# A change to a kernel

A Trainium2 kernel in Tile for eight cores. Each change is traced through the code before it is run; then its result is given, and at the end why.

## The inputs

From the reference program:

~~~python
kernel_name = 'mk_audio_tower_d1_tok_audfeat512_r4_81dd2d'
~~~

The reference program's inputs, by name, type and shape, before any split over the cores:

~~~text
x: bfloat16 [32, 125, 24]
L0_tok_W: bfloat16 [128, 120]
L0_tok_b: bfloat16 [128]
L0_tok_gamma: bfloat16 [128]
L0_tok_beta: bfloat16 [128]
L0_attn_Wq: bfloat16 [128, 128]
L0_attn_bq: bfloat16 [128]
L0_attn_Wk: bfloat16 [128, 128]
L0_attn_bk: bfloat16 [128]
L0_attn_Wv: bfloat16 [128, 128]
L0_attn_bv: bfloat16 [128]
L0_attn_Wo: bfloat16 [128, 128]
L0_attn_bo: bfloat16 [128]
L0_ffn_gate_w: bfloat16 [16, 128]
L0_ffn_re_w1: bfloat16 [16, 128, 512]
L0_ffn_re_b1: bfloat16 [16, 512]
L0_ffn_re_w2: bfloat16 [16, 512, 128]
L0_ffn_re_b2: bfloat16 [16, 128]
L0_ffn_se_w1: bfloat16 [2, 128, 512]
L0_ffn_se_b1: bfloat16 [2, 512]
L0_ffn_se_w2: bfloat16 [2, 512, 128]
L0_ffn_se_b2: bfloat16 [2, 128]
~~~

## The kernel

This version passes the check below. Lines that stand in the diff are not repeated here, as marked.

~~~python
# ... lines 1 to 3 stand in the diff
import concourse.tile as tile
from concourse import mybir
BF = mybir.dt.bfloat16
F32 = mybir.dt.float32
ACTF = mybir.ActivationFunctionType
# ... lines 9 to 14 stand in the diff
    return {"x": (("core_a", "core_b", "hbm"), None, None)}
# ... lines 16 to 79 stand in the diff
            nc.sync.dma_start(
                out=w1b[:, s : s + n, :],
                in_=bass.AP(s1.tensor, lo * H * F + 127 * F, [[0, 127], [H * F, n], [1, F]]),
            )
            nc.sync.dma_start(out=w1p[127:128, s : s + n, :], in_=ins[f"L0_ffn_{pre}_b1"][lo:hi, :].rearrange("(o e) f -> o e f", o=1))
            nc.sync.dma_start(
# ... lines 86 to 373 stand in the diff
~~~

## The check

Each version is built for the chip and then run in the instruction-level simulator with its race detector on. The run must end, and the outputs must be finite and agree with the reference within bounds. A version can fail by a data race, a semaphore race, a deadlock, NaN or inf, wrong values, a read of memory that it has not written, or a refusal by the build. The simulator fills memory that was never written with NaN and refuses most reads of bytes that still belong to an earlier tile. Tile gives a tile its slot at its first write; tiles of one tag take their slots in the order in which the code first writes them, while other ready work may be reordered; a deadlock over slots is found when the kernel is built.

## Change 1, to the kernel above

~~~diff
--- before.py
+++ after.py
@@ -1,3 +1,4 @@
+import contextlib
 import ml_dtypes
 import numpy as np
 import concourse.bass as bass
@@ -9,6 +10,7 @@
 OP = mybir.AluOpType
 AX = mybir.AxisListType
 T, NB, NT, H, F, E, SH = 121, 4, 484, 128, 512, 16, 2
+PN = 2 * T
 NE = E + SH
 ALL8 = [list(range(8))]
 def input_shard_spec():
@@ -16,64 +18,61 @@
 def _consts():
     p = np.arange(128)
     ident = np.eye(128, dtype=np.float32)
-    blk = (p[:, None] // 16 == p[None, :] // 16).astype(np.float32)
     cols = np.zeros((128, 8), np.float32)
     cols[:, 0] = (p // 16) % 2 == 0
     cols[:, 1] = (p // 16) % 2 == 1
-    cols[:, 2] = -((p % 32 == 16) | (p % 32 == 17)).astype(np.float32)
-    cols[:, 3] = -((p % 32 == 0) | (p % 32 == 1)).astype(np.float32)
-    cols[:, 4] = 1e-6
-    cols[:, 5] = -1.0
-    cols[:, 6] = -0.5
-    cols[:, 7] = np.e
-    f = np.concatenate([cols, ident], 1)
-    b = np.concatenate([ident, blk], 1).astype(ml_dtypes.bfloat16)
-    return f, b
+    cols[:, 2] = -(p % 32 == 16).astype(np.float32)
+    cols[:, 3] = -(p % 32 == 0).astype(np.float32)
+    cols[:, 4] = p == 127
+    cols[:, 5] = -0.5 * (p != 127)
+    a = np.concatenate([ident, cols], 1).astype(ml_dtypes.bfloat16)
+    blk = (p[:, None] // 16 == p[None, :] // 16).astype(np.float32)
+    cen = ident - 1.0 / 128
+    cen0 = cen.copy()
+    cen0[:, 127] = 0.0
+    mean = np.full((128, 128), 1.0 / 128, np.float32)
+    b = np.concatenate([blk, cen, cen0, mean], 1).astype(ml_dtypes.bfloat16)
+    return a, b
 def kernel(tc, ins, outs):
     nc = tc.nc
     V, S, G, PE = nc.vector, nc.scalar, nc.gpsimd, nc.tensor
     out = outs[0]
-    cf_np, cb_np = _consts()
-    cf_d = nc.inline_tensor(cf_np, name="cf_tab")
+    ca_np, cb_np = _consts()
+    ca_d = nc.inline_tensor(ca_np, name="ca_tab")
     cb_d = nc.inline_tensor(cb_np, name="cb_tab")
-    import contextlib
     with contextlib.ExitStack() as st:
         cp = st.enter_context(tc.sbuf_pool(name="const", bufs=1))
         wp = st.enter_context(tc.sbuf_pool(name="weights", bufs=1))
         fr = cp.tile([T, NB, 120], BF, name="fr")
-        x = ins["x"]
-        xa = x[:, :, :]
-        nc.sync.dma_start(out=fr[:], in_=bass.AP(xa.tensor, 0, [[24, T], [3000, NB], [1, 120]]))
-        cb = cp.tile([128, 256], BF, name="cb")
-        nc.scalar.dma_start(out=cb[:], in_=cb_d[:, :])
-        cf = cp.tile([128, 136], F32, name="cf")
-        nc.sync.dma_start(out=cf[:], in_=cf_d[:, :])
-        idb, blk = cb[:, 0:128], cb[:, 128:256]
-        idf = cf[:, 8:136]
-        me, mo, ce, co, eps6 = (cf[:, i : i + 1] for i in range(5))
-        neg1, negh, ecol = (cf[:, i : i + 1] for i in (5, 6, 7))
+        nc.sync.dma_start(out=fr[:], in_=bass.AP(ins["x"][:, :, :].tensor, 0, [[24, T], [3000, NB], [1, 120]]))
+        ca = cp.tile([128, 136], BF, name="ca")
+        nc.scalar.dma_start(out=ca[:], in_=ca_d[:, :])
+        idb = ca[:, 0:128]
         wc = cp.tile([128, 120], BF, name="wc")
-        nc.scalar.dma_start(out=wc[:], in_=ins["L0_tok_W"][:, :])
+        nc.sync.dma_start(out=wc[:], in_=ins["L0_tok_W"][:, :])
         vecs = cp.tile([128, 8], BF, name="vecs")
-        for i, k in enumerate(("L0_tok_b", "L0_tok_gamma", "L0_tok_beta", "L0_attn_bq", "L0_attn_bk", "L0_attn_bv")):
-            (nc.sync if i % 2 else nc.scalar).dma_start(out=vecs[:, i : i + 1], in_=ins[k][:].rearrange("(p o) -> p o", o=1))
+        def ldvec(eng, i, k):
+            eng.dma_start(out=vecs[:, i : i + 1], in_=ins[k][:].rearrange("(p o) -> p o", o=1))
+        ldvec(nc.scalar, 0, "L0_tok_b")
+        S.preload_act_table_set("natural_log_exp_and_others")
+        for i, k in enumerate(("L0_tok_gamma", "L0_tok_beta", "L0_attn_bq", "L0_attn_bk", "L0_attn_bv", "L0_attn_bo")):
+            ldvec(G, i + 1, k)
+        cb = cp.tile([128, 512], BF, name="cb")
+        nc.sync.dma_start(out=cb[:], in_=cb_d[:, :])
+        blk, cen, cen0, onem = (cb[:, 128 * i : 128 * i + 128] for i in range(4))
         wa = cp.tile([128, 4, 128], BF, name="wa")
         for i, k in enumerate("qkvo"):
-            (nc.sync if i % 2 else nc.scalar).dma_start(out=wa[:, i, :], in_=ins["L0_attn_W" + k][:, :])
-        bo_row = cp.tile([1, 128], BF, name="bo_row")
-        nc.sync.dma_start(out=bo_row[:], in_=ins["L0_attn_bo"][:].rearrange("(o p) -> o p", o=1))
+            nc.sync.dma_start(out=wa[:, i, :], in_=ins["L0_attn_W" + k][:, :])
         gw = cp.tile([16, 128], BF, name="gw")
         nc.sync.dma_start(out=gw[:], in_=ins["L0_ffn_gate_w"][:, :])
-        b2 = cp.tile([128, 128], BF, name="b2")
-        G.memset(b2[:], 0.0)
-        nc.sync.dma_start(out=b2[0:16, :], in_=ins["L0_ffn_re_b2"][:, :])
-        nc.sync.dma_start(out=b2[16:18, :], in_=ins["L0_ffn_se_b2"][:, :])
         w1 = wp.tile([128, NE, F], BF, name="w1")
         w1b = wp.tile([127, NE, F], BF, name="w1b")
         w1p = wp.tile([128, NE, F], BF, name="w1p")
         w2 = wp.tile([128, NE, 4, H], BF, name="w2")
         groups = [("se", 0, 2, 0), ("re", 0, 4, 2), ("re", 4, 8, 6), ("re", 8, 12, 10), ("re", 12, 16, 14)]
-        for pre, lo, hi, s in groups:
+        b2 = cp.tile([128, 128], BF, name="b2")
+        V.memset(b2[:], 0.0)
+        def load_group(pre, lo, hi, s):
             n = hi - lo
             s1 = ins[f"L0_ffn_{pre}_w1"][lo:hi]
             nc.sync.dma_start(out=w1[:, s : s + n, :], in_=s1.rearrange("e p f -> p e f"))
@@ -86,288 +85,348 @@
                 out=w2[:, s : s + n, :, :],
                 in_=ins[f"L0_ffn_{pre}_w2"][lo:hi].rearrange("e (p c) h -> p e c h", c=4),
             )
-        vf = cp.tile([128, 8], F32, name="vf")
-        V.tensor_copy(vf[:, 0:6], vecs[:, 0:6])
-        cb_, cg_, cbe_, bq_, bk_ = (vf[:, i : i + 1] for i in range(5))
+        load_group(*groups[0])
+        eps = cp.tile([128, 2], F32, name="eps")
+        V.memset(eps[:, 0:1], 1e-5)
+        V.memset(eps[:, 1:2], 1e-6)
+        eps5, eps6 = eps[:, 0:1], eps[:, 1:2]
         PT = cp.tile([128, NB, 8, 128], BF, name="PT")
+        V.memset(PT[:, :, :, T:128], 0.0)
         NM = cp.tile([T, NB, 256], BF, name="NM")
-        G.memset(NM[:], 0.0)
-        G.memset(PT[:, :, :, T:128], 0.0)
+        V.memset(NM[:], 0.0)
         vaug = cp.tile([T, NB, 8, 17], BF, name="vaug")
-        G.memset(vaug[:], 1.0)
+        V.memset(vaug[:], 1.0)
         W18 = cp.tile([T, 4, 128], BF, name="W18")
-        G.memset(W18[:], 0.0)
-        G.memset(W18[:, :, 16:18], 0.5)
-        x2 = cp.tile([T, 4, 128], F32, name="x2")
-        G.memset(x2[:, :, 127:128], 1.0)
+        V.memset(W18[:], 0.0)
+        V.memset(W18[:, :, 16:18], 0.5)
         gbuf = [cp.tile([128, 4, 492], BF, name=f"gb{i}") for i in range(3)]
         for g in gbuf:
-            G.memset(g[:, :, NT:492], 0.0)
-        dummy = cp.tile([128, 1], F32, name="dummy")
-        G.memset(dummy[:], 0.0)
-        S.preload_act_table_set('natural_log_exp_and_others')
-        ones1 = cp.tile([1, 128], BF, name="ones1")
-        G.memset(ones1[:], 1.0)
-        gwf = cp.tile([16, 128], F32, name="gwf")
-        G.tensor_copy(gwf[:], gw[:])
-        G.tensor_scalar(gwf[:, 0:127], gwf[:, 0:127], gwf[:, 127:128], None, OP.subtract)
-        G.memset(gwf[:, 127:128], 0.0)
-        ps = st.enter_context(contextlib.ExitStack())
-        pa = ps.enter_context(tc.psum_pool(name="psA", bufs=2))
+            V.memset(g[:, :, NT:492], 0.0)
+        wTs = cp.tile([128, 4, 128], BF, name="wTs")
+        V.memset(wTs[:], 0.0)
+        res = cp.tile([128, 2, 2 * H], BF, name="res")
+        V.memset(res[:], 0.0)
+        p2 = st.enter_context(tc.psum_pool(name="psL2", bufs=2))
+        pa = st.enter_context(tc.psum_pool(name="psA", bufs=2))
+        ps = contextlib.ExitStack()
         pb = ps.enter_context(tc.psum_pool(name="psB", bufs=1))
         def mm(o, l, r, start=True, stop=True):
             PE.matmul(o, l, r, start=start, stop=stop)
-        wps = pa.tile([128, 8, 128], BF, tag="m", name="wps")
-        PE.transpose(wps[0:120, 0, :], wc[:], idb)
-        fps = pa.tile([128, NB, 128], BF, tag="m", name="fps")
-        for b in range(NB):
-            PE.transpose(fps[0:120, b, 0:T], fr[:, b, :], idb[0:T, 0:T])
+        hv = [slice(PN * i, PN * i + PN) for i in range(2)]
+        wps = pb.tile([128, 128], BF, tag="s0", name="wps")
+        h = cp.tile([128, NT], F32, name="h")
+        st6 = cp.tile([128, 2, 6], F32, name="st6")
+        fT = cp.tile([120, NB, T], BF, name="fT")
         wcT = cp.tile([120, 128], BF, name="wcT")
-        V.tensor_copy(wcT[:], wps[0:120, 0, :])
-        fT = cp.tile([120, NB, T], BF, name="fT")
-        V.tensor_copy(fT[:], fps[0:120, :, 0:T])
-        hps = pa.tile([128, NT], F32, tag="m", name="hps")
-        mm(hps[:], wcT[:], fT[:].rearrange("p b t -> p (b t)"))
-        h = cp.tile([128, NT], F32, name="h")
-        S.activation(h[:], hps[:], ACTF.Relu, bias=cb_)
-        st6 = cp.tile([128, 6], F32, name="st6")
-        V.bn_stats(st6[:], h[:])
-        stall = cp.tile([128, 8, 6], F32, name="stall")
+        vf = cp.tile([128, 8], F32, name="vf")
+        fps = [pb.tile([128, 2, 128], BF, tag=f"s{q + 1}", name="fps") for q in range(2)]
+        for b in range(2):
+            PE.transpose(fps[0][0:120, b, 0:T], fr[:, b, :], idb[0:T, 0:T])
+        PE.transpose(wps[0:120, :], wc[:], idb)
+        for b in range(2):
+            PE.transpose(fps[1][0:120, b, 0:T], fr[:, 2 + b, :], idb[0:T, 0:T])
+        V.tensor_copy(fT[:, 0:2, :], fps[0][0:120, :, 0:T])
+        V.tensor_copy(wcT[:], wps[0:120, :])
+        V.tensor_copy(fT[:, 2:4, :], fps[1][0:120, :, 0:T])
+        V.tensor_copy(vf[:, 0:1], vecs[:, 0:1])
+        for q in range(2):
+            hps = pa.tile([128, PN], F32, tag="m", name="hps")
+            mm(hps[:], wcT[:], fT[:, 2 * q : 2 * q + 2, :].rearrange("p b t -> p (b t)"))
+            S.activation(h[:, hv[q]], hps[:], ACTF.Relu, bias=vf[:, 0:1])
+            V.bn_stats(st6[:, q, :], h[:, hv[q]])
+        stall = cp.tile([128, 8, 12], F32, name="stall")
         with tc.collective(replica_groups=ALL8, shared_outs=[stall[:]], sems=1) as cc:
             (recv,) = cc.sems
-            inc = cc.remote_dma_broadcast_einops(stall[:], st6[:], remote_sem=recv, repeat="R p f -> S p R f")
+            inc = cc.remote_dma_broadcast_einops(stall[:], st6[:].rearrange("p q s -> p (q s)"), remote_sem=recv, repeat="R p f -> S p R f")
             cc.wait_inc(recv, inc, acquire=[stall[:]])
-        wTps = pa.tile([128, 8, 128], BF, tag="m", name="wTps")
+        for g in groups[1:]:
+            load_group(*g)
+        nc.sync.dma_start(out=b2[0:16, :], in_=ins["L0_ffn_re_b2"][:, :])
+        nc.sync.dma_start(out=b2[16:18, :], in_=ins["L0_ffn_se_b2"][:, :])
+        cf = cp.tile([128, 8], F32, name="cf")
+        V.tensor_copy(cf[:], ca[:, 128:136])
+        me, mo, ce, co, e127, lsc = (cf[:, i : i + 1] for i in range(6))
+        V.tensor_copy(vf[:, 1:7], vecs[:, 1:7])
+        cg_, cbe_, bq_, bk_, _, bo_ = (vf[:, i : i + 1] for i in range(1, 7))
+        idf = cp.tile([128, 128], F32, name="idf")
+        V.tensor_copy(idf[:], idb)
+        wT = cp.tile([128, 4, 128], BF, name="wT")
+        wTps = pb.tile([128, 4, 128], BF, tag="s3", name="wTps")
         for i in range(4):
             PE.transpose(wTps[:, i, :], wa[:, i, :], idb)
-        wT = cp.tile([128, 4, 128], BF, name="wT")
-        V.tensor_copy(wT[:], wTps[:, 0:4, :])
-        gps = pa.tile([128, 16], F32, tag="m", name="gps")
+        S.activation(wT[:], wTps[:], ACTF.Copy)
+        gwf = cp.tile([16, 128], F32, name="gwf")
+        gm = cp.tile([16, 2], F32, name="gm")
+        V.tensor_reduce(gm[:, 0:1], gw[:], AX.X, OP.add)
+        V.tensor_scalar(gm[:, 1:2], gm[:, 0:1], 1.0 / 128, None, OP.mult)
+        V.tensor_scalar(gwf[:], gw[:], gm[:, 1:2], None, OP.subtract)
+        gps = pb.tile([128, 16], F32, tag="s0", name="gps")
         PE.transpose(gps[:], gwf[:], idf[0:16, 0:16])
         gwT = cp.tile([128, 16], F32, name="gwT")
         V.tensor_copy(gwT[:], gps[:])
-        bvb = cp.tile([128, 128], BF, name="bvb")
-        V.tensor_copy(bvb[:], vecs[:, 5:6].to_broadcast([128, 128]))
-        bops = pa.tile([128, 128], F32, tag="m", name="bops")
-        mm(bops[:], bvb[:], wT[:, 3, :], True, False)
-        mm(bops[:], ones1[:], bo_row[:], False, True)
-        bo_bc = cp.tile([T, 128], F32, name="bo_bc")
-        V.tensor_copy(bo_bc[:], bops[0:T, :])
+        bops = pb.tile([128, 1], F32, tag="s1", name="bops")
+        mm(bops[:], wT[:, 3, :], vecs[:, 5:6])
+        bop = cp.tile([128, 1], F32, name="bop")
+        V.tensor_tensor(bop[:], bops[:], bo_, OP.add)
+        V.tensor_scalar(w2[:, 0:2, :, :], w2[:, 0:2, :, :], 0.5, None, OP.mult)
         mv = cp.tile([128, 2], F32, name="mv")
         V.bn_aggr(mv[:], stall[:].rearrange("p r s -> p (r s)"))
-        AB = cp.tile([128, 4], F32, name="AB")
-        G.tensor_scalar(AB[:, 2:3], mv[:, 1:2], 1e-5, None, OP.add)
-        G.tensor_tensor(AB[:, 3:4], AB[:, 2:3], negh, OP.pow)
+        AB = cp.tile([128, 8], F32, name="AB")
+        S.activation(AB[:, 2:3], mv[:, 1:2], ACTF.Ln, bias=eps5)
+        S.activation(AB[:, 3:4], AB[:, 2:3], ACTF.Exp, scale=-0.5)
         V.tensor_tensor(AB[:, 0:1], AB[:, 3:4], cg_, OP.mult)
         V.scalar_tensor_tensor(AB[:, 1:2], mv[:, 0:1], AB[:, 0:1], cbe_, OP.mult, OP.subtract)
-        y = cp.tile([128, NT], F32, name="y")
-        V.tensor_scalar(y[:], h[:], AB[:, 0:1], AB[:, 1:2], OP.mult, OP.subtract)
-        yps = pa.tile([128, 4, 128], F32, tag="m", name="yps")
-        yv = y[:].rearrange("c (p j) -> c j p", j=4)
-        for j in range(4):
-            PE.transpose(yps[0:T, j, :], yv[:, j, :], idf)
-        def layernorm(src_of, dst_of, nm):
-            sx = cp.tile([T, 4, 6], F32, name=f"sx{nm}")
-            mvx = cp.tile([T, 4, 2], F32, name=f"mvx{nm}")
-            rs = cp.tile([T, 4], F32, name=f"rs{nm}")
-            for j in range(4):
-                V.bn_stats(sx[:, j, :], src_of(j))
-                V.bn_aggr(mvx[:, j, :], sx[:, j, :])
-            G.tensor_scalar(rs[:], mvx[:, :, 1], 1e-5, None, OP.add)
-            G.tensor_tensor(rs[:], rs[:], negh[0:T, :].to_broadcast([T, 4]), OP.pow)
-            for j in range(4):
-                d, s = dst_of(j)
-                V.tensor_scalar(d, s, mvx[:, j, 0:1], rs[:, j : j + 1], OP.subtract, OP.mult)
-        a_tok = cp.tile([T, 4, 128], BF, name="a_tok")
-        layernorm(lambda j: yps[0:T, j, :], lambda j: (a_tok[:, j, :], yps[0:T, j, :]), "1")
-        ytok = cp.tile([T, 4, 128], F32, name="ytok")
-        S.activation(ytok[:], yps[0:T, :, :], ACTF.Copy)
-        G.tensor_tensor(ytok[:], ytok[:], bo_bc[:].unsqueeze(1).to_broadcast([T, 4, 128]), OP.add)
-        aps = pa.tile([128, 4, 128], BF, tag="m", name="aps")
-        for j in range(4):
-            PE.transpose(aps[:, j, 0:T], a_tok[:, j, :], idb[0:T, 0:T])
+        def norm(src, p, nm, row127):
+            yc = pb.tile([128, PN], F32, tag=f"s{2 * p}", name="yc")
+            mm(yc[:], cen, src)
+            sq = cp.tile([128, PN], BF, name=f"sq{nm}{p}")
+            S.activation(sq[:], yc[:], ACTF.Square)
+            if row127:
+                y0 = pa.tile([128, PN], F32, tag="m", name="y0")
+                mm(y0[:], cen0, src)
+            else:
+                y0 = yc
+            vp = pb.tile([128, PN], F32, tag=f"s{2 * p + 1}", name="vp")
+            mm(vp[:], onem, sq[:])
+            lv = cp.tile([128, PN], F32, name=f"lv{nm}{p}")
+            S.activation(lv[:], vp[:], ACTF.Ln, bias=eps5)
+            rs = cp.tile([128, PN], F32, name=f"rs{nm}{p}")
+            S.activation(rs[:], lv[:], ACTF.Exp, scale=lsc if row127 else -0.5)
+            return y0, rs
+        yb = cp.tile([128, NT], BF, name="yb")
         aT = cp.tile([128, NT], BF, name="aT")
-        V.tensor_copy(aT[:].rearrange("c (p j) -> c j p", j=4), aps[:, :, 0:T])
-        kps = pa.tile([128, NT], F32, tag="m", name="kps")
-        mm(kps[:], wT[:, 1, :], aT[:])
-        qps = pa.tile([128, NT], F32, tag="m", name="qps")
-        mm(qps[:], wT[:, 0, :], aT[:])
+        for p in range(2):
+            V.tensor_scalar(yb[:, hv[p]], h[:, hv[p]], AB[:, 0:1], AB[:, 1:2], OP.mult, OP.subtract)
+        for p in range(2):
+            y0, rs = norm(yb[:, hv[p]], p, "a", False)
+            V.tensor_tensor(aT[:, hv[p]], y0[:], rs[:], OP.mult)
+        V.tensor_tensor(AB[:, 4:5], bop[:], AB[:, 1:2], OP.subtract)
+        yres = cp.tile([128, NT], F32, name="yres")
         kT = cp.tile([128, NT], BF, name="kT")
-        V.tensor_scalar(kT[:], kps[:], bk_, 0.0, OP.add, OP.max)
         qT = cp.tile([128, NT], BF, name="qT")
-        S.activation(qT[:], qps[:], ACTF.Relu, bias=bq_)
-        ksps = pa.tile([128, NT], F32, tag="m", name="ksps")
-        mm(ksps[:], blk, kT[:])
         ks = cp.tile([128, NT], F32, name="ks")
-        S.activation(ks[:], ksps[:], ACTF.Ln, bias=eps6)
         kr = cp.tile([128, NT], BF, name="kr")
-        S.activation(kr[:], ks[:], ACTF.Exp, scale=-1.0)
-        vps = pa.tile([128, NB, 128], F32, tag="m", name="vps")
-        for b in range(NB):
-            mm(vps[0:T, b, :], aT[:, b * T : (b + 1) * T], wT[:, 2, :])
-        S.activation(vaug[:, :, :, 0:16], vps[0:T, :, :].rearrange("p b (h d) -> p b h d", d=16), ACTF.Copy)
+        qh = cp.tile([128, NT], BF, name="qh")
         km = [cp.tile([128, NT], BF, name=f"km{i}") for i in range(2)]
-        for i, (m, c) in enumerate(((me, ce), (mo, co))):
-            V.tensor_scalar(km[i][:], kT[:], m, c, OP.mult, OP.add)
-        qh = cp.tile([128, NT], BF, name="qh")
-        V.tensor_tensor(qh[:], qT[:], kr[:], OP.mult)
         qm = [cp.tile([128, NT], BF, name=f"qm{i}") for i in range(2)]
-        for i, m in enumerate((me, mo)):
-            V.tensor_scalar(qm[i][:], qh[:], m, None, OP.mult)
         qa = [cp.tile([128, NT], BF, name=f"qa{i}") for i in range(2)]
         otok = cp.tile([T, NB, 128], BF, name="otok")
-        mx = cp.tile([T, 2, 2, 2, 4], F32, name="mx")
         orec = cp.tile([T, NB, 8], F32, name="orec")
-        for bp in range(2):
+        oT = cp.tile([128, NT], BF, name="oT")
+        h2 = cp.tile([128, NT], F32, name="h2")
+        h2b = cp.tile([128, NT], BF, name="h2b")
+        xT = cp.tile([128, NT], BF, name="xT")
+        lgs = cp.tile([16, NT], F32, name="lgs")
+        acc0 = p2.tile([128, 4, 128], F32, tag="l2", name="acc0")
+        def qkv(p):
+            c = hv[p]
+            kps = pb.tile([128, PN], F32, tag=f"s{2 * p}", name="kps")
+            mm(kps[:], wT[:, 1, :], aT[:, c])
+            qps = pb.tile([128, PN], F32, tag=f"s{2 * p + 1}", name="qps")
+            mm(qps[:], wT[:, 0, :], aT[:, c])
+            V.tensor_scalar(kT[:, c], kps[:], bk_, 0.0, OP.add, OP.max)
+            S.activation(qT[:, c], qps[:], ACTF.Relu, bias=bq_)
+            ksps = pa.tile([128, PN], F32, tag="m", name="ksps")
+            mm(ksps[:], blk, kT[:, c])
+            S.activation(ks[:, c], ksps[:], ACTF.Ln, bias=eps6)
+            S.activation(kr[:, c], ks[:, c], ACTF.Exp, scale=-1.0)
+            vps = pa.tile([128, 2, 128], F32, tag="m", name="vps")
+            for b in range(2):
+                mm(vps[0:T, b, :], aT[:, (2 * p + b) * T : (2 * p + b + 1) * T], wT[:, 2, :])
+            for i, (m, cc_) in enumerate(((me, ce), (mo, co))):
+                V.tensor_scalar(km[i][:, c], kT[:, c], m, cc_, OP.mult, OP.add)
+            V.tensor_tensor(qh[:, c], qT[:, c], kr[:, c], OP.mult)
+            for i, m in enumerate((me, mo)):
+                V.tensor_scalar(qm[i][:, c], qh[:, c], m, None, OP.mult)
+            S.activation(vaug[:, 2 * p : 2 * p + 2, :, 0:16], vps[0:T, :, :].rearrange("p b (h d) -> p b h d", d=16), ACTF.Copy)
+        def scores(p):
             for g in range(4):
                 sp = pb.tile([128, 2, 2, 128], F32, tag=f"s{g}", name="sp")
                 r = slice(32 * g, 32 * g + 32)
-                for b2i in range(2):
+                for b in range(2):
                     for par in range(2):
-                        c = slice((2 * bp + b2i) * T, (2 * bp + b2i + 1) * T)
-                        PE.matmul(sp[0:T, b2i, par, 0:T], qm[par][r, c], kT[r, c], start=True, stop=True, tile_position=(32 * g, 0))
-                V.tensor_reduce(mx[:, bp, :, :, g], sp[0:T, :, :, 0:T], AX.X, OP.max)
-            bs = slice(2 * bp, 2 * bp + 2)
-            hi = [NM[:, bs, 128 * i + 16 - 16 * i : 128 * i + 16 - 16 * i + 97 : 32] for i in range(2)]
-            lo = [NM[:, bs, 128 * i + 17 - 16 * i : 128 * i + 17 - 16 * i + 97 : 32] for i in range(2)]
-            for i in range(2):
-                V.tensor_copy(hi[i], mx[:, bp, :, i, :])
-                V.tensor_tensor(lo[i], mx[:, bp, :, i, :], hi[i], OP.subtract)
+                        c = slice((2 * p + b) * T, (2 * p + b + 1) * T)
+                        PE.matmul(sp[0:T, b, par, 0:T], qm[par][r, c], kT[r, c], start=True, stop=True, tile_position=(32 * g, 0))
+                V.tensor_reduce(NM[:, 2 * p : 2 * p + 2, 32 * g + 16 : 32 * g + 129 : 112], sp[0:T, :, :, 0:T], AX.X, OP.max)
+        def addmax(p):
             nmps = pa.tile([128, 2, 2, 128], BF, tag="m", name="nmps")
-            for b2i in range(2):
-                for par in range(2):
-                    PE.transpose(nmps[:, par, b2i, 0:T], NM[:, 2 * bp + b2i, par * 128 : par * 128 + 128], idb[0:T, 0:T])
-            cc2 = slice(2 * bp * T, (2 * bp + 2) * T)
             for par in range(2):
+                for b in range(2):
+                    PE.transpose(nmps[:, par, b, 0:T], NM[:, 2 * p + b, par * 128 : par * 128 + 128], idb[0:T, 0:T])
                 V.tensor_tensor(
-                    qa[par][:, cc2].rearrange("p (b t) -> p b t", b=2),
+                    qa[par][:, hv[p]].rearrange("p (b t) -> p b t", b=2),
                     nmps[:, par, :, 0:T],
-                    qm[par][:, cc2].rearrange("p (b t) -> p b t", b=2),
+                    qm[par][:, hv[p]].rearrange("p (b t) -> p b t", b=2),
                     OP.add,
                 )
+        def probs(p):
             for g in range(4):
                 sp = pb.tile([128, 2, 2, 128], F32, tag=f"s{g}", name="sp2")
                 r = slice(32 * g, 32 * g + 32)
-                for b2i in range(2):
-                    for par in range(2):
-                        c = slice((2 * bp + b2i) * T, (2 * bp + b2i + 1) * T)
-                        PE.matmul(sp[0:T, b2i, par, 0:T], km[par][r, c], qa[par][r, c], start=True, stop=True, tile_position=(32 * g, 0))
-                S.activation(PT[0:T, 2 * bp : 2 * bp + 2, 2 * g : 2 * g + 2, 0:T], sp[0:T, :, :, 0:T], ACTF.Exp)
+                for par in range(2):
+                    for b in range(2):
+                        c = slice((2 * p + b) * T, (2 * p + b + 1) * T)
+                        PE.matmul(sp[0:T, b, par, 0:T], km[par][r, c], qa[par][r, c], start=True, stop=True, tile_position=(32 * g, 0))
+                S.activation(PT[0:T, 2 * p : 2 * p + 2, 2 * g : 2 * g + 2, 0:T], sp[0:T, :, :, 0:T], ACTF.Exp)
+        def attnout(p):
+            c = hv[p]
             ops = pa.tile([128, 2, 8, 17], F32, tag="m", name="ops")
-            for b2i in range(2):
-                b = 2 * bp + b2i
-                for hh in range(8):
-                    mm(ops[:, b2i, hh, :], PT[0:T, b, hh, :], vaug[:, b, hh, :])
-            bs = slice(2 * bp, 2 * bp + 2)
+            for hh in range(8):
+                for b in range(2):
+                    mm(ops[:, b, hh, :], PT[0:T, 2 * p + b, hh, :], vaug[:, 2 * p + b, hh, :])
+            bs = slice(2 * p, 2 * p + 2)
             V.reciprocal(orec[:, bs, :], ops[0:T, :, :, 16])
-            for b2i in range(2):
-                b = 2 * bp + b2i
-                V.tensor_tensor(
-                    otok[:, b, :].rearrange("p (h d) -> p h d", d=16),
-                    ops[0:T, b2i, :, 0:16],
-                    orec[:, b, :].unsqueeze(2).to_broadcast([T, 8, 16]),
-                    OP.mult,
-                )
-        otps = pa.tile([128, 4, 128], BF, tag="m", name="otps")
-        for b in range(NB):
-            PE.transpose(otps[:, b, 0:T], otok[:, b, :], idb[0:T, 0:T])
-        oT = cp.tile([128, NB, T], BF, name="oT")
-        V.tensor_copy(oT[:], otps[:, :, 0:T])
-        wops = pa.tile([128, 4, 128], F32, tag="m", name="wops")
-        ov = oT[:].rearrange("c b t -> c (b t)").rearrange("c (p j) -> c j p", j=4)
-        for j in range(4):
-            mm(wops[0:T, j, :], ov[:, j, :], wT[:, 3, :])
-        h2 = cp.tile([T, 4, 128], F32, name="h2")
-        V.tensor_tensor(h2[:], wops[0:T, :, :], ytok[:], OP.add)
-        layernorm(lambda j: h2[:, j, :], lambda j: (x2[:, j, 0:127], h2[:, j, 0:127]), "2")
-        xps = pa.tile([128, 4, 128], F32, tag="m", name="xps")
-        for j in range(4):
-            PE.transpose(xps[:, j, 0:T], x2[:, j, :], idf[0:T, 0:T])
-        xT = cp.tile([128, NT], BF, name="xT")
-        V.tensor_copy(xT[:].rearrange("c (j p) -> c j p", j=4), xps[:, :, 0:T])
-        xTf = cp.tile([128, NT], F32, name="xTf")
-        S.activation(xTf[:].rearrange("c (j p) -> c j p", j=4), xps[:, :, 0:T], ACTF.Copy)
-        lps = pa.tile([128, 4, 16], F32, tag="m", name="lps")
-        for j in range(4):
-            mm(lps[0:T, j, :], xTf[:, j * T : (j + 1) * T], gwT[:])
+            V.tensor_tensor(
+                otok[:, bs, :].rearrange("p b (h d) -> p b h d", d=16),
+                ops[0:T, :, :, 0:16],
+                orec[:, bs, :].unsqueeze(3).to_broadcast([T, 2, 8, 16]),
+                OP.mult,
+            )
+            otps = pa.tile([128, 2, 128], BF, tag="m", name="otps")
+            for b in range(2):
+                PE.transpose(otps[:, b, 0:T], otok[:, 2 * p + b, :], idb[0:T, 0:T])
+            V.tensor_copy(oT[:, c].rearrange("c (b t) -> c b t", b=2), otps[:, :, 0:T])
+            wops = pa.tile([128, PN], F32, tag="m", name="wops")
+            mm(wops[:], wT[:, 3, :], oT[:, c])
+            V.tensor_tensor(h2b[:, c], wops[:], yres[:, c], OP.add)
+            V.tensor_tensor(h2[:, c], wops[:], yres[:, c], OP.add)
+        def jv(t, p):
+            return t[:, hv[p]].rearrange("c (q j) -> c j q", j=2)
+        def ln2(p):
+            c = hv[p]
+            y0, rs = norm(h2b[:, c], p, "b", True)
+            V.scalar_tensor_tensor(
+                xT[:, c].rearrange("c (j q) -> c q j", j=2),
+                y0[:].rearrange("c (q j) -> c q j", j=2),
+                e127,
+                rs[:].rearrange("c (q j) -> c q j", j=2),
+                OP.add,
+                OP.mult,
+            )
+            lgp = pa.tile([16, PN], F32, tag="m", name="lgp")
+            mm(lgp[:], gwT[:], h2[:, c])
+            V.tensor_tensor(lgs[:, c], lgp[:], rs[0:16, :], OP.mult)
+            for j in range(2):
+                mm(acc0[0:T, 2 * p + j, :], jv(h2, p)[:, j, :], idf[:], p == 0 and j == 0, False)
+        qkv(0)
+        scores(0)
+        qkv(1)
+        S.activation(yres[:], h[:], ACTF.Identity, bias=AB[:, 4:5], scale=AB[:, 0:1])
+        addmax(0)
+        scores(1)
+        probs(0)
+        addmax(1)
+        attnout(0)
+        probs(1)
+        ln2(0)
+        attnout(1)
+        ln2(1)
+        S.preload_act_table_set("gelu_and_others")
+        for s in range(NE):
+            G.tensor_tensor(w1p[0:127, s, :], w1[0:127, s, :], w1b[:, s, :], OP.subtract)
+        ps.close()
+        p1 = st.enter_context(tc.psum_pool(name="psL1", bufs=2))
         lg = cp.tile([T, 4, 16], F32, name="lg")
-        V.tensor_copy(lg[:], lps[0:T, :, :])
         t8 = cp.tile([T, 4, 8], F32, name="t8")
-        for j in range(4):
-            V.max(t8[:, j, :], lg[:, j, :])
         z = cp.tile([T, 4, 16], F32, name="z")
         msk = cp.tile([T, 4, 16], F32, name="msk")
+        th = cp.tile([T, 4, 16], F32, name="th")
+        den = cp.tile([T, 4, 16], F32, name="den")
         ex = cp.tile([T, 4, 16], F32, name="ex")
         sm = cp.tile([T, 4], F32, name="sm")
         wg = cp.tile([T, 4, 16], F32, name="wg")
         def bc(ap):
             return ap.to_broadcast([T, 4, 16])
-        V.tensor_tensor(z[:], lps[0:T, :, :], bc(t8[:, :, 0:1]), OP.subtract)
-        V.tensor_tensor(msk[:], lg[:], bc(t8[:, :, 3:4]), OP.is_ge)
-        S.activation(ex[:], z[:], ACTF.Exp)
-        V.tensor_reduce(sm[:], ex[:], AX.X, OP.add)
-        V.reciprocal(sm[:], sm[:])
-        V.scalar_tensor_tensor(z[:], ex[:], -1.0, bc(sm[:].unsqueeze(2)), OP.add, OP.mult)
-        S.activation(ex[:], z[:], ACTF.Exp)
-        V.tensor_tensor(ex[:], ex[:], msk[:], OP.mult)
-        V.tensor_reduce(sm[:], ex[:], AX.X, OP.add)
-        V.reciprocal(sm[:], sm[:])
-        V.tensor_tensor(wg[:], ex[:], bc(sm[:].unsqueeze(2)), OP.mult)
-        G.tensor_copy(W18[:, :, 0:16], wg[:])
-        w18ps = pa.tile([128, 4, 128], BF, tag="m", name="w18ps")
-        for j in range(4):
-            PE.transpose(w18ps[:, j, 0:T], W18[:, j, :], idb[0:T, 0:T])
-        wTs = cp.tile([128, 4, 128], BF, name="wTs")
-        G.memset(wTs[:], 0.0)
-        V.tensor_copy(wTs[:, :, 0:T], w18ps[:, :, 0:T])
-        for s in range(NE):
-            G.tensor_tensor(w1p[0:127, s, :], w1[0:127, s, :], w1b[:, s, :], OP.subtract)
-        G.tensor_scalar(w2[:, 0:2, :, :], w2[:, 0:2, :, :], 0.5, None, OP.mult)
-        ps.close()
-        p1 = st.enter_context(tc.psum_pool(name="psL1", bufs=2))
-        p2 = st.enter_context(tc.psum_pool(name="psL2", bufs=2))
+        def gate0():
+            lps = pa.tile([128, 4, 16], F32, tag="m", name="lps")
+            for p in range(2):
+                for j in range(2):
+                    PE.transpose(lps[0:T, 2 * p + j, :], jv(lgs, p)[:, j, :], idf[0:16, 0:16])
+            V.tensor_copy(lg[:], lps[0:T, :, :])
+            for j in range(4):
+                V.max(t8[:, j, :], lg[:, j, :])
+            V.tensor_tensor(z[:], lg[:], bc(t8[:, :, 0:1]), OP.subtract)
+            V.tensor_tensor(msk[:], lg[:], bc(t8[:, :, 3:4]), OP.is_ge)
+        def gate_exp():
+            S.activation(th[:], z[:], ACTF.Tanh, scale=0.5)
+        def gate_exp2():
+            V.tensor_scalar(den[:], th[:], -1.0, 1.0, OP.mult, OP.add)
+            V.reciprocal(den[:], den[:])
+            V.scalar_tensor_tensor(ex[:], th[:], 1.0, den[:], OP.add, OP.mult)
+        def gate1():
+            gate_exp2()
+            V.tensor_reduce(sm[:], ex[:], AX.X, OP.add)
+            V.reciprocal(sm[:], sm[:])
+            V.scalar_tensor_tensor(z[:], ex[:], -1.0, bc(sm[:].unsqueeze(2)), OP.add, OP.mult)
+        def gate2():
+            gate_exp2()
+            V.tensor_tensor(ex[:], ex[:], msk[:], OP.mult)
+            V.tensor_reduce(sm[:], ex[:], AX.X, OP.add)
+            V.reciprocal(sm[:], sm[:])
+            V.tensor_tensor(wg[:], ex[:], bc(sm[:].unsqueeze(2)), OP.mult)
+            V.tensor_copy(W18[:, :, 0:16], wg[:])
+            w18ps = pa.tile([128, 4, 128], BF, tag="m", name="w18ps")
+            for j in range(4):
+                PE.transpose(w18ps[:, j, 0:T], W18[:, j, :], idb[0:T, 0:T])
+            V.tensor_copy(wTs[:, :, 0:T], w18ps[:, :, 0:T])
         acc = cp.tile([T, 4, 128], F32, name="acc")
-        def l1(s):
-            gb = gbuf[s % 3]
+        allr = [cp.tile([128, 8, 2 * H], BF, name=f"allr{p}") for p in range(2)]
+        ov = out[:, :, :].rearrange("a t h -> (a t h)").rearrange("(r q p f) -> q p r f", r=8, q=2, p=T)
+        units = [(s, None) for s in range(NE - 2)] + [(s, p) for p in range(2) for s in (NE - 2, NE - 1)]
+        def l1(u):
+            s, p = units[u]
+            gb = gbuf[u % 3]
             w1v = w1p[:, s, :].rearrange("k (p c) -> k c p", c=4)
-            for hf in range(2):
-                lp = p1.tile([128, 2, 512], F32, tag="l1", name="lp")
-                for c2 in range(2):
-                    mm(lp[:, c2, 0:NT], w1v[:, 2 * hf + c2, :], xT[:])
-                S.activation(gb[:, 2 * hf : 2 * hf + 2, 0:NT], lp[:, :, 0:NT], ACTF.Gelu)
-        def l2(s, o, first, last):
-            gb = gbuf[s % 3]
-            for j in range(4):
+            if p is None:
+                for hf in range(2):
+                    lp = p1.tile([128, 2, 512], F32, tag="l1", name="lp")
+                    for c2 in range(2):
+                        mm(lp[:, c2, 0:NT], w1v[:, 2 * hf + c2, :], xT[:])
+                    S.activation(gb[:, 2 * hf : 2 * hf + 2, 0:NT], lp[:, :, 0:NT], ACTF.Gelu)
+            else:
+                lp = p1.tile([128, 4, 256], F32, tag="l1", name="lp")
+                for c in range(4):
+                    mm(lp[:, c, 0:PN], w1v[:, c, :], xT[:, hv[p]])
+                S.activation(gb[:, :, hv[p]], lp[:, :, 0:PN], ACTF.Gelu)
+        def l2(u, o, js, first, last):
+            s = units[u][0]
+            gb = gbuf[u % 3]
+            for j in js:
                 for c in range(4):
                     mm(o[:, j, :], gb[:, c, j * T : j * T + 128], w2[:, s, c, :], first and c == 0, last and c == 3)
-        osh = [p2.tile([128, 4, 128], F32, tag="l2", name="osh")]
+        def finish(p):
+            with tc.collective(replica_groups=ALL8, shared_outs=[allr[p][:]], sems=1) as cc:
+                (recv,) = cc.sems
+                inc = cc.remote_dma_broadcast_einops(allr[p][:], res[:, p, :], remote_sem=recv, repeat="R p f -> S p R f")
+                cc.wait_inc(recv, inc, acquire=[allr[p][:]])
+            if p == 0:
+                nc.sync.dma_start(out=ov[p], in_=allr[p][0:T, :, :])
+            else:
+                nc.sync.dma_start(out=ov[p][:, 0:4, :], in_=allr[p][0:T, 0:4, :])
+                nc.scalar.dma_start(out=ov[p][:, 4:8, :], in_=allr[p][0:T, 4:8, :])
+        gate0()
         l1(0)
-        for s in range(NE):
-            if s + 1 < NE:
-                l1(s + 1)
-            if s < 2:
-                sh = p2.tile([128, 4, 128], F32, tag="sh", name="sh") if False else None
-                o = p2.tile([128, 4, 128], F32, tag="l2", name="o") if s > 0 else osh[0]
+        gate_exp()
+        gate1()
+        for u, (s, p) in enumerate(units):
+            if u + 1 < len(units):
+                l1(u + 1)
+            if u == 0:
+                gate_exp()
+                l2(u, acc0, range(4), False, False)
+                gate2()
+            elif u == 1:
                 for j in range(4):
-                    for c in range(4):
-                        mm(o[:, j, :], gbuf[s % 3][:, c, j * T : j * T + 128], w2[:, s, c, :], c == 0, c == 3 and s == 0)
-                    if s == 1:
-                        mm(o[:, j, :], wTs[:, j, :], b2[:], False, True)
-                V.tensor_tensor(acc[:], o[0:T, :, :], h2[:] if s == 0 else acc[:], OP.add)
+                    l2(u, acc0, [j], False, False)
+                    mm(acc0[:, j, :], wTs[:, j, :], b2[:], False, j == 3)
+                V.tensor_copy(acc[:], acc0[0:T, :, :])
             else:
+                js = range(4) if p is None else range(2 * p, 2 * p + 2)
                 o = p2.tile([128, 4, 128], F32, tag="l2", name="o")
-                l2(s, o, True, True)
+                l2(u, o, js, True, True)
                 e = s - 2
-                for j in range(4):
-                    V.scalar_tensor_tensor(acc[:, j, :], o[0:T, j, :], wg[:, j, e : e + 1], acc[:, j, :], OP.mult, OP.add)
-        res = cp.tile([128, 4 * H], BF, name="res")
-        G.memset(res[:], 0.0)
-        V.tensor_copy(res[0:T, :], acc[:].rearrange("p j h -> p (j h)"))
-        allr = cp.tile([128, 8, 4 * H], BF, name="allr")
-        with tc.collective(replica_groups=ALL8, shared_outs=[allr[:]], sems=1) as cc:
-            (recv,) = cc.sems
-            inc = cc.remote_dma_broadcast_einops(allr[:], res[:], remote_sem=recv, repeat="R p f -> S p R f")
-            cc.wait_inc(recv, inc, acquire=[allr[:]])
-        ov2 = out[:, :, :].rearrange("a t h -> (a t h)").rearrange("(r p f) -> p r f", r=8, p=T)
-        nc.sync.dma_start(out=ov2[:, 0:4, :], in_=allr[0:T, 0:4, :])
-        nc.scalar.dma_start(out=ov2[:, 4:8, :], in_=allr[0:T, 4:8, :])
+                for j in js:
+                    dst = acc[:, j, :] if s < NE - 1 else res[0:T, j // 2, (j % 2) * H : (j % 2) * H + H]
+                    V.scalar_tensor_tensor(dst, o[0:T, j, :], wg[:, j, e : e + 1], acc[:, j, :], OP.mult, OP.add)
+                if s == NE - 1:
+                    finish(p)
~~~

### Trace

1. Hunks in order.
 - Header: adds `PN = 2 * T` = 242.
 - `_consts`: two bf16 tables, `ca` (identity plus 8 columns) and `cb` (blk, cen, cen0, mean).
 - Loads: `vecs` gains column 6 (bo), and the weight loads become `load_group`, partly moved behind the first collective.
 - Memsets move from `G` to `V`; `wTs` and `res` are zeroed early.
 - PSUM pools: `psL2`(2), `psA`(2), `psB`(1, tags s0..s3), later `psL1`(2).
 - The front is cut into halves `hv[p]`; `st6` becomes [128,2,6], `stall` [128,8,12].
 - Layernorm moves to channel-major `norm`, and the max goes straight into `NM`.
 - `acc0` collects residual, shared experts and b2 in PSUM.
 - The gate uses Tanh.
 - The last two experts are split by half, with one output collective per half.

2. PSUM space. `acc0`/`o` are 4·128·4 = 2048 B, so psL2 takes 2 banks. The largest psA tile is `ops`, 2·8·17·4 = 1088 B, so psA takes 2. psB tiles reach 2·2·128·4 = 2048 B: 4 banks. Total 8. `ps.close()` frees 4 before `psL1` takes two tiles of 4096 B. Total 8 again. psB was opened last, so closing it first keeps the nesting.

3. SBUF. Four weight arrays are 4·18432 = 73728 B; the largest others are `gbuf` 11808, `PT` 8192, two `allr` 8192 and norm scratch 9680. This is far below the 208 KiB.

4. Constants and their readers. `cf[:, 0:6]` gives me, mo, ce, co, e127, lsc, matching columns 0..5. `vf[:, 1:7]` gives gamma, beta, bq, bk, bv, bo, matching the `ldvec(G, i + 1, k)` order. Every table value (127/128, 1/128, ±1, -0.5) is exact in bf16. `cf`, `idf` and `vf` are written before their first use.

5. Slots, is there a cycle? Start: `fps[0]` on s1, `wps` on s0, `fps[1]` on s2, each released by a copy. `norm(…,0)` puts `yc` on s0 and `vp` on s1; p=1 uses s2, s3. In `ln2(0)`, `y0` holds one m slot until the multiply, which needs `rs`, which needs `vp` on s1. The s1 predecessor is `sp2` of `probs(1)`, released by its Exp, whose inputs come from `addmax(1)`, written earlier. `lgp` takes the second m slot. `attnout(1)` comes after. Every holder waits only on earlier writes. `acc0` takes an l2 slot, u=2 the other, and u=3 needs `acc0` released, done by `V.tensor_copy(acc[:], acc0[0:T, :, :])` at u=1. No cycle appears.

6. Statistics. Each core gives two groups of 242; `bn_aggr` sees 16 groups of 6 = 96 values. `AB[:,1]` = mean·A − beta, so `yb = h·A − AB1`. `AB[:,4]` = bop − AB1, so `yres` is y plus the bias. `bop` is wT[:,3]ᵀ·bv + bo, which replaces `bo_bc`.

7. Layernorm algebra. `cen` is symmetric, giving y minus mean; `onem` on the squares gives the variance on all partitions. For ln2, `cen0` zeroes output row 127; `e127` adds 1; `lsc` is 0 there, so `rs` = exp(0) = 1. `xT` row 127 is 1, which multiplies b1 in `w1p[127:128]`. Row 127 of the normalised input is minus the sum of the others, and `w1 - w1b` carries that. The gate uses `gw` minus its mean times `h2` times `rs[0:16]`, equal to gating the centred vector.

8. Attention. `NM[:, …, 32*g+16 : 32*g+129 : 112]` gives columns 32g+16 and 32g+128; for g=3, 112 and 224, inside 256. The transposed rows are 32g+16 for even heads and 32g for odd, matching `ce` and `co`. The reduce output is [T,2,2], b then par, as `sp` is. The max is rounded to bf16 once, without the low part. Does that shift values? The same rounded max enters numerator and the ones column of `vaug`, so it cancels. A max is not a sum, so bf16 output loses nothing further.

9. Row tiles. Each g writes its own `s{g}` bank, so different row tiles do not share a bank.

10. `acc0` groups: only `p == 0 and j == 0` has start. The Trainium skill's PSUM page says the first matmul clears bits over the whole bank in the quadrants written; 121 partitions cover all four. j=1,2,3 then find clear bits and overwrite on disjoint columns; later expert matmuls accumulate. TensorE keeps order on one bank. Rows 121..127: `l2` writes `acc0[:, j, :]` with 128 rows after a 121-row write, so by the same page those rows add onto stale bytes, possibly NaN. Who reads them? `acc0[0:T, :, :]` only. They never reach an output; a remaining risk is a simulator that objects to the add itself.

11. Final stop: only `j == 3` of b2 stops. The page states last_mm has no observable effect, so the read is of complete sums, ordered by tile dependencies.

12. Token mapping. `jv` gives token 242p + 2q + j; `acc0` block 2p+j, row q. `xT` column is 242p + 121j + q, which is `(2p+j)*T + q`, the slice `l2` uses. `res` row q, half p, column (j%2)·128: token 242p+2q+j. `ov` splits 484·128 as q=2, p=121, f=256. They agree.

13. Expert loop. u=0: s=0, `gate_exp` second pass after `gate1`, then `gate2` writes `wg`. u=1: `wTs` and b2 close `acc0`. u=2: `wg[..., 0]` is ready. u=16..19 are (16,0),(17,0),(16,1),(17,1), buffers 1,2,0,1. `l2` for j=1 at p=0 reads columns 121..248; 242..248 hold u=13's finite gelu and feed only rows 121..127. For j=3 columns 484..490 are zero. `lp` [128,4,256] keeps each 242-column matmul inside a bank.

14. Gate: (1+tanh(z/2))/(1−tanh(z/2)) = exp(z) with z ≤ 0, so the denominator lies in [1,2]. The second argument (ex−1)/sum is also ≤ 0. The mask comes from `lg`, unchanged by this.

15. Collectives. `stall` and each `allr[p]` are single-use tiles under their own names, each with its own `sems=1` context and acquire before the read. `res[:, 0, :]` is sent while `res[:, 1, :]` is written later: disjoint bytes. Semaphore assignment inside the builder is not printed.

16. VectorE ops have at most one PSUM tensor each (as with `lgp`, `wops`, `nmps`, `y0`). BF16 transposes write BF16 PSUM tiles and `gps`, `lps` are F32 from F32. Access patterns stay within four dimensions.

17. Forecast: no fault was found. The riskiest new access is the 128-row accumulation onto the 121-row `acc0`; `V.tensor_copy(acc[:], acc0[0:T, :, :])` keeps the stale rows out. Smaller doubts are bf16 layernorm inputs and the extra collective.

Verdict before the run: it passes the check (chance of passing: 75 in 100).

### Result

The version read memory that it had not written, or went out of bounds.

~~~text
concourse.bass_interp.WorkerFailure: Worker process crashed during simulation: 1 (exit code 1), 2 (exit code 1), 3 (exit code 1), 4 (exit code 1), 5 (exit code 1), 6 (exit code 1), 7 (exit code 1), 8 (exit code 1)
Worker 1 raised RuntimeError: Attempt to read data for psum tensor acc0_293 (id: 13) accessed memory that's partially uninitialized
(The other workers' errors are in this exception's `raised`, and on stderr.)
~~~

## Trying a fix

Step 10 found this fault: the message's `acc0_293` is the tile whose rows 121 to 127 `l2` adds onto. A repair must give all 128 rows defined bytes before any add; one memset at allocation does so and keeps the 128-column weights.

~~~diff
--- before.py
+++ after.py
@@ -219,4 +219,5 @@
         lgs = cp.tile([16, NT], F32, name="lgs")
         acc0 = p2.tile([128, 4, 128], F32, tag="l2", name="acc0")
+        V.memset(acc0[:], 0.0)
         def qkv(p):
             c = hv[p]
~~~

Every byte of `acc0` is zero before the first matmul, so an add onto rows 121 to 127 reads zeros, and live rows get the same sums whether their bits are set or clear. The memset only takes the free l2 slot earlier, and PSUM space is unchanged. The remaining risk is a second fault in the later expert loop, the numeric bounds or the two output collectives, which the run had not reached. Chance of passing: 80 in 100.

The patched version stopped with an error in the simulator.

~~~text
concourse.bass_interp.WorkerFailure: Worker process crashed during simulation: 1 (exit code 1), 2 (exit code 1), 3 (exit code 1), 4 (exit code 1), 5 (exit code 1), 6 (exit code 1), 7 (exit code 1), 8 (exit code 1)
Worker 1 raised RuntimeError: I-605: start=False matmul into acc0_293 outside an open accumulation group in that PSUM bank (none started, already stopped, or the data belongs to another group): missing start=True?
(The other workers' errors are in this exception's `raised`, and on stderr.)
~~~

### A second try, on top of the first

The first patch fell short: the uninitialised read is gone, but a memset gives bytes, not membership of an accumulation group. The new message, I-605, reports a start=False matmul into `acc0_293` on data that no open group in the bank owns. Only `p == 0 and j == 0` starts one, and it writes block 0, rows 0 to 120. Blocks 1 to 3 and rows 121 to 127 are then first reached by start=False matmuls, in `ln2` or `l2`; the message does not say which. A repair must open one group over 128 rows and 512 columns before every add. A start=True matmul of the still zero `wTs` with the finite `cb` does that, so the memset goes and `ln2` only accumulates.

~~~diff
--- before.py
+++ after.py
@@ -219,5 +219,5 @@
         lgs = cp.tile([16, NT], F32, name="lgs")
         acc0 = p2.tile([128, 4, 128], F32, tag="l2", name="acc0")
-        V.memset(acc0[:], 0.0)
+        mm(acc0[:].rearrange("p j h -> p (j h)"), wTs[:, 0, :], cb[:], True, False)
         def qkv(p):
             c = hv[p]
@@ -309,5 +309,5 @@
             V.tensor_tensor(lgs[:, c], lgp[:], rs[0:16, :], OP.mult)
             for j in range(2):
-                mm(acc0[0:T, 2 * p + j, :], jv(h2, p)[:, j, :], idf[:], p == 0 and j == 0, False)
+                mm(acc0[0:T, 2 * p + j, :], jv(h2, p)[:, j, :], idf[:], False, False)
         qkv(0)
         scores(0)
~~~

The opening matmul writes zeros to the whole 2048-byte bank in all four quadrants, so every later add meets written data of an open group. It overlaps each of them, which also fixes its place before them. `gate2` overwrites `wTs` only after this read. The new risk is that only `j == 3` stops the group, which a check of the read might dislike; numeric bounds and the output collectives are still untested. Chance of passing: 80 in 100.

The patched version passed the check.

The patched version passed, so defined bytes in an open group satisfy the check; it was not run on a chip. The patch cures the fault and gives up nothing of the change, at one more matmul. In the tries, "A repair must give all 128 rows defined bytes" and "A repair must open one group" are too strong: for the uninitialised rows, 121-row outputs in the `acc0` matmuls are another place, not run. Neither error gives its matmul's line in the kernel, and the last patch covers both rows 121 to 127 and blocks 1 to 3, so its pass does not tell which of them raised I-605.

## Why change 1 failed

The Trainium skill's PSUM page says that a matmul write sets the written bit for its columns on all 32 partitions of a quadrant and leaves the data of the inactive partitions untouched; a matmul without start then adds there. The page also says that VectorE writes leave those bits alone; and, as the second run shows, zeros from VectorE open no group. Before the change each block began with a 128-row matmul at `c == 0`, and VectorE added `h2`.

On a chip the seven rows would hold junk, but only `acc0[0:T, :, :]` is copied out, so by the code the output is unharmed (not run).

The trace in hindsight. Step 10 went wrong. It found the exact place: "those rows add onto stale bytes, possibly NaN". It then closed it with "They never reach an output", leaving the simulator's objection as "a remaining risk". Whether a consumer uses the rows was the wrong test: the stated check fails a read of unwritten memory, and an accumulating matmul reads its destination. The two printed extents and the page's per-quadrant bits decide it before any run. Step 17 repeated the error by letting the later `tensor_copy` close an access made earlier.

The first try asked only for defined bytes and left open which group owns them; the second run showed that the check asks for both.

Step 13 is loose: stale columns come from u=13 only for u=16; u=17 uses buffer 2 and meets those of u=14. The conclusion stands.

To carry over. When a PSUM accumulation is seeded by one matmul and continued by others with start False, compare their partition extents: a continuation wider than the seed can add onto rows that nobody wrote, even if those rows are never copied out. Seed the whole extent with a start=True matmul, or keep the continuations to the seed's rows; a memset gives bytes but opens no group.
